# A change to a kernel

A Trainium2 kernel in Tile for eight cores. Each change is traced through the code before it is run; then its result is given, and at the end why.

## The inputs

From the reference program:

~~~python
kernel_name = 'mk_macaron_d1_jaxref_r4_07f131'
~~~

The reference program's inputs, by name, type and shape, before any split over the cores:

~~~text
L0_attn_x: bfloat16 [4, 1024, 256]
L0_attn_ln1_w: bfloat16 [256]
L0_attn_ln2_w: bfloat16 [256]
L0_attn_wq: bfloat16 [256, 256]
L0_attn_wk: bfloat16 [256, 256]
L0_attn_wv: bfloat16 [256, 256]
L0_attn_wo: bfloat16 [256, 256]
L0_attn_wi: bfloat16 [256, 16]
L0_attn_bi: bfloat16 [16]
L0_attn_wf: bfloat16 [256, 16]
L0_attn_bf: bfloat16 [16]
L0_attn_w_gate: bfloat16 [256, 704]
L0_attn_w_up: bfloat16 [256, 704]
L0_attn_w_down: bfloat16 [704, 256]
L0_ffn_gate_W: bfloat16 [8, 256]
L0_ffn_gate_b: bfloat16 [8]
L0_ffn_wi_W: bfloat16 [1024, 256]
L0_ffn_wi_b: bfloat16 [1024]
L0_ffn_wo_W: bfloat16 [256, 1024]
L0_ffn_wo_b: bfloat16 [256]
L0_ffn_lora_A: bfloat16 [8, 4, 256]
L0_ffn_lora_B: bfloat16 [8, 1024, 4]
~~~

## The kernel

This version passes the check below.

~~~python
from contextlib import ExitStack
from concourse import bass, mybir
F32 = mybir.dt.float32
BF = mybir.dt.bfloat16
F16 = mybir.dt.float16
I32 = mybir.dt.int32
U32 = mybir.dt.uint32
A = mybir.AluOpType
AF = mybir.ActivationFunctionType
NEG = -1.0e30
def input_shard_spec():
    return {"L0_attn_x": (("core_a", "core_b"), "hbm", None)}
def kernel(tc, ins, outs):
    nc = tc.nc
    V, S, G, T = nc.vector, nc.scalar, nc.gpsimd, nc.tensor
    i_ = lambda k: ins["L0_" + k]
    with ExitStack() as es:
        cp = es.enter_context(tc.tile_pool(name="cp", bufs=1))
        wk = es.enter_context(tc.tile_pool(name="wk", bufs=2))
        psu = es.enter_context(tc.tile_pool(name="psu", bufs=1, space=bass.MemoryType.PSUM))
        ps = es.enter_context(tc.tile_pool(name="ps", bufs=2, space=bass.MemoryType.PSUM))
        def C(shape, dt, name):
            return cp.tile(shape, dt, name=name)
        U = psu.tile([128, 4, 512], F32, name="U")
        def PT(dt=F32, name="tr"):
            return ps.tile([128, 512 if dt == F32 else 1024], dt, name=name, tag="tr")
        def PD(name="dn"):
            return ps.tile([128, 512], F32, name=name, tag="dn")
        S.preload_act_table_set("natural_log_exp_and_others")
        x_in = C([128, 4, 256], BF, "x_in")
        xv = i_("attn_x").rearrange("a (s p) d -> p (a s) d", p=128)
        ga_n = C([40, 256], BF, "ga_n")
        wi_n = C([128, 8, 256], BF, "wi_n")
        wiv = i_("ffn_wi_W").rearrange("(t p) d -> p t d", p=128)
        bias_n = C([4, 128], BF, "bias_n")
        gb_r = C([1, 40], BF, "gb_r")
        lbX = C([32, 4096], BF, "lbX")
        lbs = i_("ffn_lora_B").rearrange("e f r -> e (f r)")
        biasR = C([128, 128], BF, "biasR")
        wo_n = C([128, 2, 1024], BF, "wo_n")
        wov = i_("ffn_wo_W").rearrange("(t p) f -> p t f", p=128)
        wob = C([128, 256], BF, "wob")
        bif = C([1, 32], BF, "bif")
        nc.sync.dma_start(out=x_in[:, 0:2, :], in_=xv[:, 0:2, :])
        S.dma_start(out=wi_n[:, 0:4, :], in_=wiv[:, 0:4, :])
        nc.sync.dma_start(out=ga_n[0:8, :], in_=i_("ffn_gate_W")[:, :])
        nc.sync.dma_start(out=ga_n[8:40, :], in_=i_("ffn_lora_A").rearrange("e r d -> (e r) d"))
        V.memset(gb_r[:], 0.0)
        nc.sync.dma_start(out=gb_r[0:1, 0:8], in_=i_("ffn_gate_b").rearrange("(o e) -> o e", o=1))
        nc.sync.dma_start(out=x_in[:, 2:4, :], in_=xv[:, 2:4, :])
        S.dma_start(out=wi_n[:, 4:8, :], in_=wiv[:, 4:8, :])
        wib = i_("ffn_wi_b").rearrange("(b t p) -> b t p", b=4, t=2)
        V.memset(biasR[:], 0.0)
        for b in range(4):
            nc.sync.dma_start(out=biasR[32 * b:32 * b + 2, :], in_=wib[b])
        for r in range(4):
            nc.sync.dma_start(out=lbX[8 * r:8 * r + 8, 0:4093], in_=lbs[:, r:r + 4093])
        nc.sync.dma_start(out=wo_n[:], in_=wov)
        nc.sync.dma_start(out=bias_n[0:2, :], in_=i_("attn_ln1_w").rearrange("(t p) -> t p", p=128))
        nc.sync.dma_start(out=bias_n[2:4, :], in_=i_("attn_ln2_w").rearrange("(t p) -> t p", p=128))
        nc.sync.dma_start(out=wob[:], in_=i_("ffn_wo_b").rearrange("(o d) -> o d", o=1).to_broadcast([128, 256]))
        nc.sync.dma_start(out=bif[0:1, 0:16], in_=i_("attn_bf").rearrange("(o e) -> o e", o=1))
        nc.sync.dma_start(out=bif[0:1, 16:32], in_=i_("attn_bi").rearrange("(o e) -> o e", o=1))
        def ldw(nm, cols):
            t = C([128, 2, cols], BF, "n_" + nm)
            nc.sync.dma_start(out=t[:], in_=i_("attn_" + nm).rearrange("(k p) c -> p k c", p=128))
            return t
        wf_n = ldw("wf", 16)
        wi_a = ldw("wi", 16)
        wk_n = ldw("wk", 256)
        wv_n = ldw("wv", 256)
        wq_n = ldw("wq", 256)
        wo_a = C([128, 2, 256], BF, "wo_a")
        for k in range(2):
            for g2 in range(2):
                for hg in range(2):
                    r0 = hg * 128 + k * 64 + g2 * 32
                    p0 = g2 * 64 + hg * 32
                    nc.sync.dma_start(out=wo_a[p0:p0 + 32, k, :], in_=i_("attn_wo")[r0:r0 + 32, :])
        wg_n = ldw("w_gate", 704)
        wu_n = ldw("w_up", 704)
        wd = C([128, 6, 256], BF, "wd")
        nc.sync.dma_start(out=wd[:, 0:4, :], in_=i_("attn_w_down")[0:512, :].rearrange("(t p) d -> p t d", p=128))
        nc.sync.dma_start(out=wd[0:96, 4:6, :], in_=i_("attn_w_down")[512:704, :].rearrange("(t p) d -> p t d", p=96))
        ones = C([128, 128], BF, "ones")
        zer = C([128, 272], BF, "zer")
        V.memset(ones[:], 1.0)
        V.memset(zer[:], 0.0)
        eps5 = C([128, 1], F32, "eps5")
        V.memset(eps5[:], 1e-5)
        eps6 = C([128, 1], F32, "eps6")
        V.memset(eps6[:], 1e-6)
        eps11 = C([128, 1], F32, "eps11")
        V.memset(eps11[:], 1e-11)
        mhalf = C([128, 2], F32, "mhalf")
        V.memset(mhalf[:], -0.5)
        par = C([128, 2, 4], F32, "par")
        V.memset(par[:, 0, :], 0.0)
        V.memset(par[:, 1, :], 1.0)
        pin = [C([128, 2, 5], F32, f"pin{h}") for h in range(2)]
        for h in range(2):
            V.memset(pin[h][:], 0.0)
        V.memset(pin[0][:, :, 0], 1.0)
        p_i = C([128, 1], I32, "p_i")
        G.iota(p_i[:], [[0, 1]], base=0, channel_multiplier=1)
        fr = C([128, 128], F32, "fr")
        G.iota(fr[:], [[1, 128]], base=0, channel_multiplier=0, allow_small_or_imprecise_dtypes=True)
        er = C([128, 4, 8, 4], F32, "er")
        G.iota(er[:], [[0, 4], [1, 8], [0, 4]], base=0, channel_multiplier=0, allow_small_or_imprecise_dtypes=True)
        lbc = C([32, 4, 8, 4], F32, "lbc")
        G.iota(lbc[:], [[0, 4], [1, 8], [8, 4]], base=0, channel_multiplier=0, allow_small_or_imprecise_dtypes=True)
        jf = C([128, 8, 64], F32, "jf")
        G.iota(jf[:], [[1, 8], [0, 64]], base=0, channel_multiplier=0, allow_small_or_imprecise_dtypes=True)
        tf = C([128, 8, 64], F32, "tf")
        G.iota(tf[:], [[0, 8], [1, 64]], base=0, channel_multiplier=0, allow_small_or_imprecise_dtypes=True)
        rp = C([128, 16, 16], F32, "rp")
        G.iota(rp[:], [[1, 16], [0, 16]], base=0, channel_multiplier=0, allow_small_or_imprecise_dtypes=True)
        p_f = C([128, 1], F32, "p_f")
        V.tensor_copy(p_f[:], p_i[:])
        ident16 = C([128, 128], F16, "ident16")
        V.tensor_scalar(ident16[:], fr[:], p_f[:, 0:1], None, A.is_equal)
        ident = C([128, 128], BF, "ident")
        V.tensor_copy(ident[:], ident16[:])
        ci = C([128, 6], I32, "ci")
        cf = C([128, 6], F32, "cf")
        V.tensor_scalar(ci[:, 0:1], p_i[:], 7, None, A.bitwise_and)
        V.tensor_scalar(ci[:, 1:2], p_i[:], 4, 1, A.arith_shift_right, A.bitwise_and)
        V.tensor_scalar(ci[:, 2:3], p_i[:], 3, 1, A.arith_shift_right, A.bitwise_and)
        V.tensor_scalar(ci[:, 3:4], p_i[:], 63, None, A.bitwise_and)
        V.tensor_scalar(ci[:, 4:5], p_i[:], 5, None, A.arith_shift_right)
        V.tensor_scalar(ci[:, 5:6], p_i[:], 31, None, A.bitwise_and)
        V.tensor_copy(cf[:], ci[:])
        j8, b16, b8, s64, cgi, p31 = [cf[:, i:i + 1] for i in range(6)]
        sel_lb = C([32, 128], BF, "sel_lb")
        V.tensor_scalar(sel_lb[:], lbc[:].rearrange("p a e r -> p (a e r)"), p_f[0:32, 0:1], None, A.is_equal)
        onesbd = C([128, 2, 256], BF, "onesbd")
        V.tensor_scalar(onesbd[:], jf[:, 0:2, :].unsqueeze(2).to_broadcast([128, 2, 4, 64]), p31, None, A.is_equal)
        nspl = C([128, 1], F32, "nspl")
        hj = C([128, 1], F32, "hj")
        c32 = C([128, 1], F32, "c32")
        onejf = C([128, 8, 64], BF, "onejf")
        maskneg = C([128, 8, 64], BF, "maskneg")
        maskHG = C([128, 2, 64], BF, "maskHG")
        selneg = C([128, 2, 64], BF, "selneg")
        cgm = C([128, 4, 64], BF, "cgm")
        oh32 = C([128, 32], BF, "oh32")
        repsel = C([128, 2, 128], BF, "repsel")
        rmask = C([128, 64], F32, "rmask")
        em = C([128, 2], F32, "em")
        em34 = C([128, 2, 17], F32, "em34")
        Vbd = [C([128, 4, 8, 2, 17], BF, f"Vbd{h}") for h in range(2)]
        gx = [C([128, 2, 34, 5], F32, f"gx{h}") for h in range(2)]
        dCm = [C([128, 2, 34, 5], F32, f"dCm{h}") for h in range(2)]
        def late_consts():
            V.tensor_scalar(nspl[:], b8, -1.0, None, A.mult)
            V.scalar_tensor_tensor(hj[:], b16, 8.0, j8, A.mult, A.add)
            V.scalar_tensor_tensor(c32[:], cgi, 8.0, j8, A.mult, A.add)
            V.tensor_scalar(em[:], fr[:, 0:2], b16, None, A.is_equal)
            V.tensor_scalar(rmask[:], tf[:, 0, :], 0.0, None, A.is_gt)
            V.tensor_scalar(oh32[:], fr[:, 0:32], c32[:, 0:1], None, A.is_equal)
            V.tensor_scalar(maskHG[:], jf[:, 0:2, :], b16, None, A.is_equal)
            V.tensor_scalar(selneg[:], jf[:, 0:2, :], b16, -1.0, A.is_equal, A.mult)
            V.tensor_scalar(cgm[:], jf[:, 0:4, :], cgi, None, A.is_equal)
            V.tensor_scalar(repsel[:].rearrange("p h (j r) -> p (h j) r", r=16), rp[:], hj[:, 0:1], None, A.is_equal)
            V.tensor_scalar(em34[:], jf[:, 0:2, 0:17], b16, None, A.is_equal)
            V.tensor_scalar(onejf[:], jf[:], j8, None, A.is_equal)
            V.tensor_scalar(maskneg[:], tf[:], s64, NEG, A.is_lt, A.mult)
        gaT = C([128, 2, 40], BF, "gaT")
        lnT = C([128, 4], F32, "lnT")
        wiT = C([128, 2, 8, 128], BF, "wiT")
        lbT = C([128, 8, 128], BF, "lbT")
        woT = C([128, 8, 256], BF, "woT")
        def prep_ga():
            pt = PT(BF)
            T.transpose(pt[:, 0:40], ga_n[:, 0:128], ident[0:40, 0:40])
            T.transpose(pt[:, 40:80], ga_n[:, 128:256], ident[0:40, 0:40])
            V.tensor_copy(gaT[:], pt[:, 0:80].rearrange("p (k c) -> p k c", k=2))
        def prep_wi(h):
            pt = PT(BF)
            pv = pt[:].rearrange("p (k t f) -> p k t f", k=2, t=4)
            for t in range(4):
                for k in range(2):
                    T.transpose(pv[:, k, t, :], wi_n[:, h * 4 + t, k * 128:(k + 1) * 128], ident[:])
            S.copy(wiT[:, 0, h * 4:h * 4 + 4, :], pv[:, 0])
            V.tensor_copy(wiT[:, 1, h * 4:h * 4 + 4, :], pv[:, 1])
        def prep_lb():
            lbv = lbX[:].rearrange("p (f r) -> p f r", r=4)
            for h in range(2):
                pl = PD()
                T.matmul(pl[:], lhsT=sel_lb[:], rhs=lbv[:, h * 512:(h + 1) * 512, 0], start=True, stop=True)
                S.copy(lbT[:, h * 4:h * 4 + 4, :], pl[:].rearrange("p (t f) -> p t f", t=4))
        def prep_wo():
            for h in range(2):
                pt = PT(BF)
                pv = pt[:].rearrange("p (t k d) -> p t k d", t=4, k=2)
                for t in range(4):
                    for k in range(2):
                        T.transpose(pv[:, t, k, :], wo_n[:, k, (h * 4 + t) * 128:(h * 4 + t + 1) * 128], ident[:])
                S.mul(woT[:, h * 4:h * 4 + 2, :], pv[:, 0:2].rearrange("p t k d -> p t (k d)"), 0.5)
                V.tensor_scalar(woT[:, h * 4 + 2:h * 4 + 4, :], pv[:, 2:4].rearrange("p t k d -> p t (k d)"), 0.5, None, A.mult)
        def prep_ln():
            pt = PT(BF)
            T.transpose(pt[:, 0:4], bias_n[:], ident[0:4, 0:4])
            V.tensor_copy(lnT[:], pt[:, 0:4])
        def stats(xt):
            mv = wk.tile([128, 2, 2], F32, name="mv", tag="mv", bufs=4)
            for q, a in enumerate(xt):
                st = wk.tile([128, 6], F32, name="st", tag="st", bufs=4)
                V.bn_stats(st[:], a)
                V.bn_aggr(mv[:, q, :], st[:])
            return mv
        last_exp = [None]
        def rsqrt_act(src, bias, scale=1.0, n=2):
            l = wk.tile([128, 2], F32, name="rl", tag="rl", bufs=4)
            S.activation(l[:, 0:n], src, AF.Ln, bias=bias, scale=scale)
            r = wk.tile([128, 2], F32, name="rr", tag="rr", bufs=8)
            last_exp[0] = S.activation(r[:, 0:n], l[:, 0:n], AF.Exp, scale=-0.5)
            return r
        def rsqrt_pool(src, eps, n=2, scale=None):
            v1 = wk.tile([128, 2], F32, name="v1", tag="v1", bufs=4)
            if scale is None:
                V.tensor_scalar(v1[:, 0:n], src, eps, None, A.add)
            else:
                V.tensor_scalar(v1[:, 0:n], src, scale, eps, A.mult, A.add)
            r = wk.tile([128, 2], F32, name="rr", tag="rr", bufs=8)
            G.tensor_tensor(r[:, 0:n], v1[:, 0:n], mhalf[:, 0:n], A.pow)
            return r
        def transp(src):
            pt = PT(F16)
            pv = pt[:, 0:512].rearrange("p (k r) -> p k r", k=2)
            for q in range(2):
                for k in range(2):
                    T.transpose(pv[:, k, q * 128:(q + 1) * 128], src[:, q, k * 128:(k + 1) * 128], ident16[:])
            return pv
        def tile2(dt, nm, n=256, bufs=2):
            return wk.tile([128, 2, n], dt, name=nm, tag=nm, bufs=bufs)
        def ffn_a(xs, h, act):
            mv = stats([xs[:, 2 * h + q, :] for q in range(2)])
            rs = rsqrt_act(mv[:, :, 1], eps5[:, 0:1]) if act else rsqrt_pool(mv[:, :, 1], 1e-5)
            xn = tile2(F16, "xn")
            for q in range(2):
                V.tensor_scalar(xn[:, q, :], xs[:, 2 * h + q, :], mv[:, q, 0:1], rs[:, q:q + 1], A.subtract, A.mult)
            pv = transp(xn)
            xT = tile2(F16, "xT")
            S.copy(xT[:], pv)
            return xT
        def ffn_router(xT):
            pr = PT()
            prv = pr[:, 0:80].rearrange("p (q c) -> p q c", q=2)
            zm = wk.tile([128, 2, 4, 32], BF, name="zm", tag="zm")
            for q in range(2):
                for k in range(2):
                    T.matmul(prv[:, q, :], lhsT=xT[:, k, q * 128:(q + 1) * 128], rhs=gaT[:, k, :], start=(k == 0), stop=False)
                T.matmul(prv[:, q, :], lhsT=ones[0:1, :], rhs=gb_r[:], start=False, stop=True)
            pz = PT(BF)
            m8 = wk.tile([128, 2, 8], F32, name="m8", tag="m8")
            i8 = wk.tile([128, 2, 8], U32, name="i8", tag="i8")
            idf = wk.tile([128, 2], F32, name="idf", tag="idf")
            for q in range(2):
                V.max(m8[:, q], prv[:, q, 0:8])
            for q in range(2):
                V.max_index(i8[:, q], m8[:, q], prv[:, q, 0:8])
            V.tensor_copy(idf[:], i8[:, :, 0])
            for q in range(2):
                V.scalar_tensor_tensor(zm[:, q], er[:].rearrange("p a e r -> p a (e r)"), idf[:, q:q + 1], prv[:, q, 8:40].unsqueeze(1).to_broadcast([128, 4, 32]), A.is_equal, A.mult)
                T.transpose(pz[:, q * 128:(q + 1) * 128], zm[:, q].rearrange("p a c -> p (a c)"), ident[:])
            zT = wk.tile([128, 256], BF, name="zT", tag="zT")
            V.tensor_copy(zT[:], pz[:, 0:256])
            return zT
        def ffn_up(xT):
            for b in range(4):
                T.matmul(U[:, b, :], lhsT=biasR[32 * b:32 * b + 2, :], rhs=onesbd[32 * b:32 * b + 2].rearrange("p a t -> p (a t)"), start=True, stop=False, skip_group_check=True, tile_position=(32 * b, 0))
            for b in range(4):
                for t in range(2):
                    for k in range(2):
                        T.matmul(U[:, b, t * 256:(t + 1) * 256], lhsT=wiT[:, k, 2 * b + t, :], rhs=xT[:, k, :], start=False, stop=False, skip_group_check=True)
        def ffn_lora(zT):
            it = wk.tile([128, 8, 256], BF, name="it", tag="it")
            for t in range(2):
                for b in range(4):
                    T.matmul(U[:, b, t * 256:(t + 1) * 256], lhsT=lbT[32 * b:32 * b + 32, 2 * b + t, :], rhs=zT[32 * b:32 * b + 32, :], start=False, stop=True, skip_group_check=True, tile_position=(32 * b, 0))
            for b in range(4):
                o = it[:, 2 * b:2 * b + 2, :].rearrange("p t r -> p (t r)")
                if b % 2 == 0:
                    S.activation(o, U[:, b, :], AF.Relu)
                else:
                    V.tensor_scalar(o, U[:, b, :], 0.0, None, A.max)
            return it
        def ffn_down(it, h, out_cb):
            for q in range(2):
                pd = PD()
                for ft in range(8):
                    T.matmul(pd[:, 0:256], lhsT=it[:, ft, q * 128:(q + 1) * 128], rhs=woT[:, ft, :], start=(ft == 0), stop=(ft == 7))
                out_cb(2 * h + q, pd[:, 0:256])
        xres0 = C([128, 4, 256], F32, "xres0")
        x1 = C([128, 4, 256], F32, "x1")
        u = C([128, 4, 256], F32, "u")
        hT = [C([128, 2, 256], F16, f"hT{h}") for h in range(2)]
        def cb0(r, p):
            V.tensor_tensor(x1[:, r, :], p, xres0[:, r, :], A.add)
        xT0 = ffn_a(x_in, 0, True)
        prep_ga()
        zT0 = ffn_router(xT0)
        prep_wi(0)
        prep_wi(1)
        ffn_up(xT0)
        prep_lb()
        it0 = ffn_lora(zT0)
        xT1 = ffn_a(x_in, 1, True)
        prep_wo()
        G.tensor_scalar(wob[:], wob[:], 0.5, None, A.mult)
        for r in range(4):
            G.tensor_tensor(xres0[:, r, :], x_in[:, r, :], wob[:], A.add)
        zT1 = ffn_router(xT1)
        ffn_down(it0, 0, cb0)
        def ln2(h):
            mv = stats([x1[:, 2 * h + q, :] for q in range(2)])
            rh = rsqrt_act(mv[:, :, 1], eps11[:, 0:1], 1.0 + 1e-6)
            ru = rsqrt_act(mv[:, :, 1], eps5[:, 0:1])
            hn = tile2(F16, "hn")
            for q in range(2):
                V.tensor_scalar(hn[:, q, :], x1[:, 2 * h + q, :], mv[:, q, 0:1], rh[:, q:q + 1], A.subtract, A.mult)
            pv = transp(hn)
            S.copy(hT[h][:], pv)
            for q in range(2):
                V.tensor_scalar(u[:, 2 * h + q, :], x1[:, 2 * h + q, :], mv[:, q, 0:1], ru[:, q:q + 1], A.subtract, A.mult)
        ln2(0)
        ffn_up(xT1)
        it1 = ffn_lora(zT1)
        ffn_down(it1, 1, cb0)
        late_consts()
        for h in range(2):
            G.memset(Vbd[h][:], 0.0)
            G.memset(gx[h][:, :, :, 0], 0.0)
        G.memset(dCm[0][:, :, :, 0], 0.0)
        prep_ln()
        wfA = C([128, 2, 2, 2, 8], F16, "wfA")
        bfA = C([1, 2, 2, 8], BF, "bfA")
        for s in range(2):
            for k in range(2):
                G.tensor_tensor(wfA[:, k, :, s, :], wf_n[:, k, :].rearrange("p (g j) -> p g j", g=2), lnT[:, k:k + 1].unsqueeze(2).to_broadcast([128, 2, 8]), A.mult)
            G.tensor_copy(bfA[:, :, s, :], bif[:, 0:16].rearrange("o (g j) -> o g j", g=2))
        def scalew(src, cols, l, nm):
            t = C([128, 2, cols], F16, nm)
            G.tensor_tensor(t[:], src[:], lnT[:, l:l + 2].unsqueeze(2).to_broadcast([128, 2, cols]), A.mult)
            return t
        wi16 = scalew(wi_a, 16, 0, "wi16")
        wkk = scalew(wk_n, 256, 0, "wkk")
        wv = scalew(wv_n, 256, 0, "wv")
        wq = scalew(wq_n, 256, 0, "wq")
        ln2(1)
        fs = [C([128, 64], BF, f"fs{h}") for h in range(2)]
        Bst = [C([128, 2, 64], BF, f"Bst{h}") for h in range(2)]
        W = [C([128, 4, 8], F32, f"W{h}") for h in range(2)]
        g = [C([128, 2, 4, 64], F16, f"g{h}") for h in range(2)]
        kw = [C([128, 4, 8, 16], F16, f"kw{h}") for h in range(2)]
        Cl = [C([128, 68, 5], BF, f"Cl{h}") for h in range(2)]
        gp = [C([128, 2, 5], F32, f"gp{h}") for h in range(2)]
        for h in range(2):
            G.memset(gp[h][:], 0.0)
        pfx = [C([128, 2, 5], F32, f"pfx{h}") for h in range(2)]
        def state(h):
            pg = PT()
            for cg in range(4):
                o = pg[32 * cg:32 * cg + 32, 0:64]
                T.matmul(o, lhsT=bfA[:].rearrange("o a b c -> o (a b c)"), rhs=ones[0:1, 0:64], start=True, stop=False, tile_position=(0, 32 * cg))
                for k in range(2):
                    T.matmul(o, lhsT=wfA[:, k].rearrange("p a b c -> p (a b c)"), rhs=hT[h][:, k, 64 * cg:64 * cg + 64], start=False, stop=(k == 1), tile_position=(0, 32 * cg))
            nz = wk.tile([128, 64], F32, name="nz", tag="nz")
            V.tensor_scalar(nz[:], pg[:, 0:64], -1.0, 40.0, A.mult, A.min)
            ez = wk.tile([128, 64], F32, name="ez", tag="ez")
            S.activation(ez[:], nz[:], AF.Exp)
            Lz = wk.tile([128, 64], F32, name="Lz", tag="Lz")
            S.activation(Lz[:], ez[:], AF.Ln, bias=1.0)
            Gc = wk.tile([128, 64], F32, name="Gc", tag="Gc")
            V.tensor_tensor_scan(Gc[:], rmask[:], Lz[:], 0.0, A.mult, A.add)
            Ghi = wk.tile([128, 64], BF, name="Ghi", tag="Ghi")
            V.tensor_copy(Ghi[:], Gc[:])
            V.scalar_tensor_tensor(fs[h][:], Ghi[:], nspl[:, 0:1], Gc[:], A.mult, A.add)
            V.tensor_tensor(Bst[h][:], fs[h][:].unsqueeze(1).to_broadcast([128, 2, 64]), maskHG[:], A.mult)
            BDe = wk.tile([128, 32], BF, name="BDe", tag="BDe")
            V.tensor_tensor(BDe[:], oh32[:], fs[h][:, 63:64].to_broadcast([128, 32]), A.mult)
            fsM = wk.tile([128, 4, 64], BF, name="fsM", tag="fsM")
            V.tensor_tensor(fsM[:], fs[h][:].unsqueeze(1).to_broadcast([128, 4, 64]), cgm[:], A.mult)
            pi = PT()
            piv = pi[:, 0:32].rearrange("p (c j) -> p c j", c=4)
            for hg in range(2):
                sl = slice(64 * hg, 64 * hg + 64)
                T.matmul(piv[sl], lhsT=ones[0:1, 0:64], rhs=bif[0:1, 16 + 8 * hg:24 + 8 * hg].unsqueeze(1).to_broadcast([1, 4, 8]), start=True, stop=False, skip_group_check=True, tile_position=(0, 64 * hg))
            for hg in range(2):
                sl = slice(64 * hg, 64 * hg + 64)
                for c in range(4):
                    for k in range(2):
                        T.matmul(piv[sl, c, :], lhsT=hT[h][:, k, 64 * c:64 * c + 64], rhs=wi16[:, k, 8 * hg:8 * hg + 8], start=False, stop=(k == 1), skip_group_check=True, tile_position=(0, 64 * hg))
            ic = wk.tile([128, 4, 8], F32, name="ic", tag="ic")
            V.tensor_scalar(ic[:], piv, -10.0, 10.0, A.max, A.min)
            ie = wk.tile([128, 4, 8], F32, name="ie", tag="ie")
            S.activation(ie[:], ic[:], AF.Exp)
            for hg in range(2):
                sl = slice(64 * hg, 64 * hg + 64)
                G.tensor_copy(Vbd[h][sl, :, :, hg, 16], ie[sl])
            pvv = PD()
            for c in range(4):
                for hg in range(2):
                    sl = slice(64 * hg, 64 * hg + 64)
                    for k in range(2):
                        T.matmul(pvv[sl, c * 128:(c + 1) * 128], lhsT=hT[h][:, k, 64 * c:64 * c + 64], rhs=wv[:, k, hg * 128:(hg + 1) * 128], start=(k == 0), stop=(k == 1), tile_position=(0, 64 * hg))
            for hg in range(2):
                sl = slice(64 * hg, 64 * hg + 64)
                V.tensor_tensor(Vbd[h][sl, :, :, hg, 0:16].rearrange("p c j d -> p (c j) d"), pvv[sl].rearrange("p (c d) -> p c d", d=16), ie[sl].rearrange("p c j -> p (c j)").unsqueeze(2).to_broadcast([64, 32, 16]), A.mult)
            pkk = PD()
            for c in range(4):
                for hg in range(2):
                    sl = slice(64 * hg, 64 * hg + 64)
                    for k in range(2):
                        T.matmul(pkk[sl, c * 128:(c + 1) * 128], lhsT=hT[h][:, k, 64 * c:64 * c + 64], rhs=wkk[:, k, hg * 128:(hg + 1) * 128], start=(k == 0), stop=(k == 1), tile_position=(0, 64 * hg))
            pw = PT()
            T.matmul(pw[:, 0:32], lhsT=Bst[h][:].rearrange("p h s -> p (h s)"), rhs=oh32[:], start=True, stop=False)
            T.matmul(pw[:, 0:32], lhsT=selneg[:].rearrange("p h s -> p (h s)"), rhs=BDe[:], start=False, stop=True)
            S.activation(W[h][:].rearrange("p c j -> p (c j)"), pw[:, 0:32], AF.Exp)
            V.tensor_tensor(kw[h][:].rearrange("p c j e -> p (c j) e"), pkk[:].rearrange("p (c e) -> p c e", e=16), W[h][:].rearrange("p c j -> p (c j)").unsqueeze(2).to_broadcast([128, 32, 16]), A.mult)
            pp = PT()
            for hg in range(2):
                T.matmul(pp[:, hg * 256:(hg + 1) * 256], lhsT=repsel[:, hg, :], rhs=fsM[:].rearrange("p c t -> p (c t)"), start=True, stop=True)
            S.activation(g[h][:].rearrange("p h c t -> p (h c t)"), pp[:], AF.Exp, scale=-1.0)
            for hg in range(2):
                G.tensor_copy(gx[h][:, hg, :, 1:5], g[h][:, hg, :, 63].unsqueeze(1).to_broadcast([128, 34, 4]))
            for hg in range(2):
                pc = PT()
                sl = slice(64 * hg, 64 * hg + 64)
                for c in range(4):
                    for gg in range(4):
                        T.matmul(pc[32 * gg:32 * gg + 32, c * 34:(c + 1) * 34].rearrange("p (j v) -> p j v", j=2), lhsT=kw[h][sl, c, 2 * gg:2 * gg + 2, :].rearrange("p j e -> p (j e)"), rhs=Vbd[h][sl, c, 2 * gg:2 * gg + 2, hg, :], start=True, stop=True, skip_group_check=True, tile_position=(64 * hg, 32 * gg))
                V.tensor_tensor(dCm[h][:, hg, :, 1:5], pc[:, 0:136].rearrange("p (c v) -> p v c", c=4), em34[:].rearrange("p j v -> p (j v)").unsqueeze(2).to_broadcast([128, 34, 4]), A.mult)
            if h:
                G.tensor_copy(dCm[1][:, :, :, 0], Cl[0][:, :, 4].rearrange("p (h v) -> p h v", h=2))
            V.tensor_tensor_scan(Cl[h][:].rearrange("p x k -> p (x k)"), gx[h][:].rearrange("p h v k -> p (h v k)"), dCm[h][:].rearrange("p h v k -> p (h v k)"), 0.0, A.mult, A.add)
        state(0)
        state(1)
        snd = C([128, 68], BF, "snd")
        V.tensor_copy(snd[:], Cl[1][:, :, 4])
        evy = C([128, 8, 68], BF, "evy")
        with tc.collective(replica_groups=[list(range(8))], shared_outs=[evy[:]], sems=1) as cco:
            (recv,) = cco.sems
            inc = cco.remote_dma_broadcast_einops(evy[:], snd[:], remote_sem=recv, repeat="R p f -> S p R f")
            cco.wait_inc(recv, inc, acquire=[evy[:]])
        pid = V.partition_id()
        odd = pid % 2
        prev = (pid // 2) * 2
        pm = C([128, 1], F32, "pm")
        V.tensor_copy(pm[:], par[:, bass.ds(odd, 1), 0])
        kT = [C([128, 2, 256], F16, f"kT{h}") for h in range(2)]
        qT = [C([128, 2, 256], F16, f"qT{h}") for h in range(2)]
        qm = [C([128, 2, 2, 256], F16, f"qm{h}") for h in range(2)]
        qg = [C([128, 2, 256], F16, f"qg{h}") for h in range(2)]
        qf = [C([128, 2, 256], F16, f"qf{h}") for h in range(2)]
        D = [C([128, 4, 8, 64], F16, f"D{h}") for h in range(2)]
        P = [C([128, 4, 8, 64], F16, f"P{h}") for h in range(2)]
        def bulk(h):
            pq = PD()
            for hg in range(2):
                for k in range(2):
                    T.matmul(pq[:, hg * 256:(hg + 1) * 256], lhsT=wkk[:, k, hg * 128:(hg + 1) * 128], rhs=hT[h][:, k, :], start=(k == 0), stop=(k == 1))
            S.copy(kT[h][:].rearrange("p k r -> p (k r)"), pq[:])
            pq = PD()
            for hg in range(2):
                for k in range(2):
                    T.matmul(pq[:, hg * 256:(hg + 1) * 256], lhsT=wq[:, k, hg * 128:(hg + 1) * 128], rhs=hT[h][:, k, :], start=(k == 0), stop=(k == 1))
            S.copy(qT[h][:].rearrange("p k r -> p (k r)"), pq[:])
            for e in range(2):
                V.tensor_scalar(qm[h][:, e], qT[h][:], em[:, e:e + 1], None, A.mult)
            BD = wk.tile([128, 8, 64], BF, name="BD", tag="BD")
            V.tensor_tensor(BD[:], fs[h][:].unsqueeze(1).to_broadcast([128, 8, 64]), onejf[:], A.mult)
            for cg in range(4):
                T.matmul(U[:, cg, :], lhsT=ident[:], rhs=maskneg[:].rearrange("p j t -> p (j t)"), start=True, stop=False)
            for cg in range(4):
                r = slice(32 * cg, 32 * cg + 32)
                T.matmul(U[:, cg, :], lhsT=selneg[r].rearrange("p h s -> p (h s)"), rhs=BD[r].rearrange("p j t -> p (j t)"), start=False, stop=False, tile_position=(32 * cg, 0))
            for cg in range(4):
                r = slice(32 * cg, 32 * cg + 32)
                T.matmul(U[:, cg, :], lhsT=Bst[h][r].rearrange("p h s -> p (h s)"), rhs=onejf[r].rearrange("p j t -> p (j t)"), start=False, stop=True, tile_position=(32 * cg, 0))
            for cg in range(4):
                S.activation(D[h][:, cg].rearrange("p j t -> p (j t)"), U[:, cg, :], AF.Exp)
            V.tensor_tensor(qg[h][:].rearrange("p k r -> p (k r)"), qT[h][:].rearrange("p k r -> p (k r)"), g[h][:].rearrange("p h c t -> p (h c t)"), A.mult)
            psc = [PD(), PD(), PT(), PT()]
            for c in range(4):
                for hg in range(2):
                    for gg in range(4):
                        r = slice(32 * gg, 32 * gg + 32)
                        T.matmul(psc[gg][64 * hg:64 * hg + 64, c * 128:(c + 1) * 128].rearrange("p (e t) -> p e t", e=2), lhsT=kT[h][r, hg, 64 * c:64 * c + 64], rhs=qm[h][r, :, hg, 64 * c:64 * c + 64], start=True, stop=True, skip_group_check=True, tile_position=(32 * gg, 64 * hg))
            for gg in range(4):
                V.tensor_tensor(P[h][:, :, 2 * gg:2 * gg + 2, :].rearrange("p c e t -> p c (e t)"), psc[gg][:].rearrange("p (c x) -> p c x", c=4), D[h][:, :, 2 * gg:2 * gg + 2, :].rearrange("p c e t -> p c (e t)"), A.mult)
            if h:
                V.tensor_copy(pin[1][:, :, 0], pfx[0][:, :, 4])
            G.tensor_copy(gp[h][:, :, 1:5], g[h][:, :, :, 63])
            V.tensor_tensor_scan(pfx[h][:].rearrange("p h k -> p (h k)"), gp[h][:].rearrange("p h k -> p (h k)"), pin[h][:].rearrange("p h k -> p (h k)"), 0.0, A.mult, A.add)
            V.tensor_tensor(qf[h][:].rearrange("p h (c t) -> p h c t", t=64), qg[h][:].rearrange("p h (c t) -> p h c t", t=64), pfx[h][:, :, 0:4].unsqueeze(3).to_broadcast([128, 2, 4, 64]), A.mult)
        bulk(0)
        bulk(1)
        pyv = U[:, :, 0:272].rearrange("p g (s h j v) -> p g s h j v", s=4, h=2, j=2)
        for gg in range(4):
            T.matmul(U[:, gg, 0:272], lhsT=zer[:, 0:128], rhs=zer[:], start=True, stop=False, skip_group_check=True)
        def intra(h):
            for cg in range(4):
                c = 4 * h + cg
                rp_ = slice(64 * (c % 2), 64 * (c % 2) + 64)
                for j in range(8):
                    T.matmul(pyv[rp_, j // 2, c // 2, :, j % 2, :], lhsT=P[h][:, cg, j, :], rhs=Vbd[h][:, cg, j], start=False, stop=False, skip_group_check=True, tile_position=(0, 64 * (c % 2)))
        def inter(h, q_, st_, skip):
            for cg in range(4):
                c = 4 * h + cg
                if c < skip:
                    continue
                rp_ = slice(64 * (c % 2), 64 * (c % 2) + 64)
                for hg in range(2):
                    for gg in range(4):
                        r = slice(32 * gg, 32 * gg + 32)
                        T.matmul(pyv[rp_, gg, c // 2, hg].rearrange("p j v -> p (j v)"), lhsT=q_[h][r, hg, 64 * cg:64 * cg + 64], rhs=st_(h, cg, r, hg), start=False, stop=False, skip_group_check=True, tile_position=(32 * gg, 64 * (c % 2)))
        for h in range(2):
            intra(h)
            inter(h, qg, lambda h, cg, r, hg: Cl[h][r, hg * 34:(hg + 1) * 34, cg], 1)
        Cib = C([128, 68], BF, "Cib")
        V.tensor_scalar(Cib[:], evy[:, bass.ds(prev, 1), :].squeeze(1), pm[:, 0:1], None, A.mult)
        for h in range(2):
            inter(h, qf, lambda h, cg, r, hg: Cib[r, hg * 34:(hg + 1) * 34], 0)
        z = C([128, 4, 256], F32, "z")
        x2 = C([128, 4, 256], F32, "x2")
        x3 = C([128, 4, 256], F32, "x3")
        xres1 = C([128, 4, 256], F32, "xres1")
        pya = U[:, :, 0:272].rearrange("p g (a v) -> p g a v", v=17)
        def post(h):
            den = wk.tile([128, 4, 8], F32, name="den", tag="den")
            S.activation(den[:], pya[:, :, 8 * h:8 * h + 8, 16], AF.Abs)
            dm = wk.tile([128, 4, 8], F32, name="dm", tag="dm")
            V.tensor_scalar(dm[:], den[:], 1.0, None, A.max)
            rd = wk.tile([128, 4, 8], F32, name="rd", tag="rd")
            V.reciprocal(rd[:], dm[:])
            y = tile2(F16, "y")
            for q in range(2):
                V.tensor_tensor(y[:, q].rearrange("p (g a d) -> p g a d", g=4, a=4), pya[:, :, 8 * h + 4 * q:8 * h + 4 * q + 4, 0:16], rd[:, :, 4 * q:4 * q + 4].unsqueeze(3).to_broadcast([128, 4, 4, 16]), A.mult)
            pv = transp(y)
            yT = tile2(F16, "yT")
            S.copy(yT[:], pv)
            ss = wk.tile([128, 2], F32, name="ss", tag="ss")
            for q in range(2):
                r = 2 * h + q
                pw = PD()
                for k in range(2):
                    T.matmul(pw[:, 0:256], lhsT=yT[:, k, q * 128:(q + 1) * 128], rhs=wo_a[:, k, :], start=(k == 0), stop=(k == 1))
                V.tensor_tensor(z[:, r, :], pw[:, 0:256], u[:, r, :], A.add)
                sq = wk.tile([128, 256], BF, name="sq", tag="sq")
                S.activation(sq[:], z[:, r, :], AF.Square, accum_out=ss[:, q:q + 1])
                G.tensor_tensor(x2[:, r, :], z[:, r, :], x1[:, r, :], A.add)
            rr = rsqrt_act(ss[:], eps6[:, 0:1], 1.0 / 256) if h == 0 else rsqrt_pool(ss[:], 1e-6, scale=1.0 / 256)
            hn = tile2(F16, "hn")
            for q in range(2):
                V.tensor_scalar(hn[:, q, :], z[:, 2 * h + q, :], rr[:, q:q + 1], None, A.mult)
            pv = transp(hn)
            h2T = tile2(F16, "h2T")
            S.copy(h2T[:], pv)
            return h2T
        h2T0 = post(0)
        with tc.issue_after(last_exp[0].ins):
            S.preload_act_table_set("silu_and_others")
        h2T1 = post(1)
        wg = scalew(wg_n, 704, 2, "wg")
        wu = scalew(wu_n, 704, 2, "wu")
        fo = [0, 128, 256, 384, 512, 608]
        def mlp(h, h2T):
            mt = wk.tile([128, 6, 256], BF, name="mt", tag="mt")
            for pr in range(3):
                n = 128 if pr < 2 else 96
                bg, bu = (2 * pr) % 4, (2 * pr + 1) % 4
                for w, b in ((wg, bg), (wu, bu)):
                    for t in range(2):
                        f0 = fo[2 * pr + t]
                        for k in range(2):
                            T.matmul(U[0:n, b, t * 256:(t + 1) * 256], lhsT=w[:, k, f0:f0 + n], rhs=h2T[:, k, :], start=(k == 0), stop=(k == 1))
                sg = wk.tile([128, 512], BF, name="sg", tag="sg", bufs=3)
                S.activation(sg[0:n, :], U[0:n, bg, :], AF.Silu)
                V.tensor_tensor(mt[0:n, 2 * pr:2 * pr + 2, :].rearrange("p t r -> p (t r)"), U[0:n, bu, :], sg[0:n, :], A.mult)
            for q in range(2):
                r = 2 * h + q
                pd = PD()
                for t in range(6):
                    n = 128 if t < 4 else 96
                    T.matmul(pd[:, 0:256], lhsT=mt[0:n, t, q * 128:(q + 1) * 128], rhs=wd[0:n, t, :], start=(t == 0), stop=(t == 5))
                V.tensor_tensor(x3[:, r, :], pd[:, 0:256], x2[:, r, :], A.add)
                G.tensor_tensor(xres1[:, r, :], x3[:, r, :], wob[:], A.add)
        fin = C([128, 4, 256], BF, "fin")
        allo = [C([128, 8, 512], BF, f"allo{r}") for r in range(2)]
        ov = outs[0].rearrange("b (h s p) d -> s p (b h) d", h=2, p=128)
        def cb1(r, p):
            V.tensor_tensor(fin[:, r, :], p, xres1[:, r, :], A.add)
        def gather(h):
            with tc.collective(replica_groups=[list(range(8))], shared_outs=[allo[h][:]], sems=1) as cco:
                inc = cco.remote_dma_broadcast_einops(allo[h][:], fin[:, 2 * h:2 * h + 2, :].rearrange("p q d -> p (q d)"), remote_sem=cco.sems[0], repeat="R p f -> S p R f")
                cco.wait_inc(cco.sems[0], inc, acquire=[allo[h][:]])
            for q in range(2):
                nc.sync.dma_start(out=ov[2 * h + q], in_=allo[h][:, :, q * 256:(q + 1) * 256])
        mlp(0, h2T0)
        xT0 = ffn_a(x3, 0, False)
        zT0 = ffn_router(xT0)
        mlp(1, h2T1)
        ffn_up(xT0)
        it0 = ffn_lora(zT0)
        xT1 = ffn_a(x3, 1, False)
        zT1 = ffn_router(xT1)
        ffn_down(it0, 0, cb1)
        ffn_up(xT1)
        gather(0)
        it1 = ffn_lora(zT1)
        ffn_down(it1, 1, cb1)
        gather(1)
~~~

## The check

Each version is built for the chip and then run in the instruction-level simulator with its race detector on. The run must end, and the outputs must be finite and agree with the reference within bounds. A version can fail by a data race, a semaphore race, a deadlock, NaN or inf, wrong values, a read of memory that it has not written, or a refusal by the build. The simulator fills memory that was never written with NaN and refuses most reads of bytes that still belong to an earlier tile. Tile gives a tile its slot at its first write; tiles of one tag take their slots in the order in which the code first writes them, while other ready work may be reordered; a deadlock over slots is found when the kernel is built. The race detector takes semaphore waits and drains, with what follows from them, as order. Queue order serves between TensorE's matmuls and transposes, except in the row-tile case below; on another engine it does not order a compute instruction's write after an earlier compute instruction's read, whatever the distance. It also counts as data races, when nothing orders them, two engines on one PSUM bank and 32-partition quadrant, reads included; two matmuls from different row tiles of one tiling mode into one bank and quadrant; and two Pool instructions in which different Q7 cores both read or both write the same 16 partitions, the cores being counted from each operand's start partition. A wait on an engine's compute instruction covers its earlier compute instructions. Most reads of SBUF or PSUM bytes last written under another tensor's name are refused, padding included.

## Change 1, to the kernel above

~~~diff
--- before.py
+++ after.py
@@ -51,8 +51,7 @@
         S.dma_start(out=wi_n[:, 4:8, :], in_=wiv[:, 4:8, :])
         wib = i_("ffn_wi_b").rearrange("(b t p) -> b t p", b=4, t=2)
         V.memset(biasR[:], 0.0)
-        for b in range(4):
-            nc.sync.dma_start(out=biasR[32 * b:32 * b + 2, :], in_=wib[b])
+        nc.sync.dma_start(out=biasR[:].rearrange("(b x) f -> b x f", b=4)[:, 0:2, :], in_=wib)
         for r in range(4):
             nc.sync.dma_start(out=lbX[8 * r:8 * r + 8, 0:4093], in_=lbs[:, r:r + 4093])
         nc.sync.dma_start(out=wo_n[:], in_=wov)
@@ -105,36 +104,37 @@
         G.iota(p_i[:], [[0, 1]], base=0, channel_multiplier=1)
         fr = C([128, 128], F32, "fr")
         G.iota(fr[:], [[1, 128]], base=0, channel_multiplier=0, allow_small_or_imprecise_dtypes=True)
-        er = C([128, 4, 8, 4], F32, "er")
-        G.iota(er[:], [[0, 4], [1, 8], [0, 4]], base=0, channel_multiplier=0, allow_small_or_imprecise_dtypes=True)
         lbc = C([32, 4, 8, 4], F32, "lbc")
         G.iota(lbc[:], [[0, 4], [1, 8], [8, 4]], base=0, channel_multiplier=0, allow_small_or_imprecise_dtypes=True)
         jf = C([128, 8, 64], F32, "jf")
         G.iota(jf[:], [[1, 8], [0, 64]], base=0, channel_multiplier=0, allow_small_or_imprecise_dtypes=True)
+        er = C([128, 4, 8, 4], F32, "er")
+        G.iota(er[:], [[0, 4], [1, 8], [0, 4]], base=0, channel_multiplier=0, allow_small_or_imprecise_dtypes=True)
         tf = C([128, 8, 64], F32, "tf")
         G.iota(tf[:], [[0, 8], [1, 64]], base=0, channel_multiplier=0, allow_small_or_imprecise_dtypes=True)
         rp = C([128, 16, 16], F32, "rp")
         G.iota(rp[:], [[1, 16], [0, 16]], base=0, channel_multiplier=0, allow_small_or_imprecise_dtypes=True)
-        p_f = C([128, 1], F32, "p_f")
-        V.tensor_copy(p_f[:], p_i[:])
-        ident16 = C([128, 128], F16, "ident16")
-        V.tensor_scalar(ident16[:], fr[:], p_f[:, 0:1], None, A.is_equal)
-        ident = C([128, 128], BF, "ident")
-        V.tensor_copy(ident[:], ident16[:])
-        ci = C([128, 6], I32, "ci")
-        cf = C([128, 6], F32, "cf")
-        V.tensor_scalar(ci[:, 0:1], p_i[:], 7, None, A.bitwise_and)
-        V.tensor_scalar(ci[:, 1:2], p_i[:], 4, 1, A.arith_shift_right, A.bitwise_and)
-        V.tensor_scalar(ci[:, 2:3], p_i[:], 3, 1, A.arith_shift_right, A.bitwise_and)
-        V.tensor_scalar(ci[:, 3:4], p_i[:], 63, None, A.bitwise_and)
-        V.tensor_scalar(ci[:, 4:5], p_i[:], 5, None, A.arith_shift_right)
-        V.tensor_scalar(ci[:, 5:6], p_i[:], 31, None, A.bitwise_and)
-        V.tensor_copy(cf[:], ci[:])
-        j8, b16, b8, s64, cgi, p31 = [cf[:, i:i + 1] for i in range(6)]
-        sel_lb = C([32, 128], BF, "sel_lb")
-        V.tensor_scalar(sel_lb[:], lbc[:].rearrange("p a e r -> p (a e r)"), p_f[0:32, 0:1], None, A.is_equal)
-        onesbd = C([128, 2, 256], BF, "onesbd")
-        V.tensor_scalar(onesbd[:], jf[:, 0:2, :].unsqueeze(2).to_broadcast([128, 2, 4, 64]), p31, None, A.is_equal)
+        with tc.manual_schedule(engines={mybir.EngineType.DVE}):
+            p_f = C([128, 1], F32, "p_f")
+            V.tensor_copy(p_f[:], p_i[:])
+            ident16 = C([128, 128], F16, "ident16")
+            V.tensor_scalar(ident16[:], fr[:], p_f[:, 0:1], None, A.is_equal)
+            ident = C([128, 128], BF, "ident")
+            V.tensor_copy(ident[:], ident16[:])
+            ci = C([128, 6], I32, "ci")
+            cf = C([128, 6], F32, "cf")
+            V.tensor_scalar(ci[:, 0:1], p_i[:], 7, None, A.bitwise_and)
+            V.tensor_scalar(ci[:, 1:2], p_i[:], 4, 1, A.arith_shift_right, A.bitwise_and)
+            V.tensor_scalar(ci[:, 2:3], p_i[:], 3, 1, A.arith_shift_right, A.bitwise_and)
+            V.tensor_scalar(ci[:, 3:4], p_i[:], 63, None, A.bitwise_and)
+            V.tensor_scalar(ci[:, 4:5], p_i[:], 5, None, A.arith_shift_right)
+            V.tensor_scalar(ci[:, 5:6], p_i[:], 31, None, A.bitwise_and)
+            V.tensor_copy(cf[:], ci[:])
+            j8, b16, b8, s64, cgi, p31 = [cf[:, i:i + 1] for i in range(6)]
+            sel_lb = C([32, 128], BF, "sel_lb")
+            V.tensor_scalar(sel_lb[:], lbc[:].rearrange("p a e r -> p (a e r)"), p_f[0:32, 0:1], None, A.is_equal)
+            onesbd = C([128, 2, 256], BF, "onesbd")
+            V.tensor_scalar(onesbd[:], jf[:, 0:2, :].unsqueeze(2).to_broadcast([128, 2, 4, 64]), p31, None, A.is_equal)
         nspl = C([128, 1], F32, "nspl")
         hj = C([128, 1], F32, "hj")
         c32 = C([128, 1], F32, "c32")
~~~

### Trace

1. The diff, hunk by hunk.
 - Hunk 1: four loads of `biasR[32 * b:32 * b + 2, :]` from `wib[b]` become one load. Its destination is `biasR[:].rearrange("(b x) f -> b x f", b=4)[:, 0:2, :]` and its source is all of `wib`.
 - Hunk 2a: tile `er` and its `iota` move after `jf`; shapes and arguments are the same.
 - Hunk 2b: the VectorE constants from `p_f` to `onesbd` are wrapped in `tc.manual_schedule(engines={mybir.EngineType.DVE})`; the statements themselves keep their order.
 - No PSUM bank, no pool tag and no explicit semaphore is touched.

2. Hunk 1, shapes. `wib` is `"(b t p) -> b t p"` with b=4, t=2, so p=128 and the source is [4, 2, 128]. The destination view of [128, 128] is [4, 32, 128], cut to [4, 2, 128]. Shapes agree, and both sides move 1024 bf16 elements. Both dtypes are as in the earlier four loads, so no cast is introduced on the sync queue.

3. Hunk 1, the pattern in numbers. A row of `biasR` is 128 elements, 256 bytes. In flat terms the destination is [[32*128, 4], [128, 2], [1, 128]]. The first dimension steps 32 partitions and the second steps one whole row, meaning one partition. The earlier form had a two-partition first dimension and one free dimension per load, so this is a new kind of operand.

4. Is such an operand read as flat indices by a DMA? The Trainium skill, on DMA Bandwidth & Descriptors, says an SBUF-side pattern whose non-leading dimension steps whole partitions builds and runs but mis-addresses: the partition comes from dim 0 only and later steps stay inside that partition's row. The page exempts a destination walked through a DGE shape register. Nothing printed here uses such a register; the slice is static. Its advice is separate DMAs, which is what the removed loop was.

5. Running the load under that rule.
 - b=0, x=0: partition 0, bytes 0 to 255 of the `biasR` row receive `wib[0,0]`, as intended.
 - b=0, x=1: the step of 128 elements stays in partition 0, so bytes 256 to 511 from the tensor's start receive `wib[0,1]`. The row is only 256 bytes long, so this is past the tensor. Partition 1 receives nothing.
 - b=1: partition 32 is right for x=0, and partition 33 gets nothing.
 - b=3: partition 96 is right, and partition 97 gets nothing.
 So rows 1, 33, 65 and 97 keep the zeros of `V.memset(biasR[:], 0.0)`. They are written memory, hence finite, not NaN.

6. Who reads those rows? `ffn_up` does `T.matmul(U[:, b, :], lhsT=biasR[32 * b:32 * b + 2, :], rhs=onesbd[32 * b:32 * b + 2]...)`. `onesbd` is one where `jf[:, 0:2]` equals `p31`, so row 32b selects the t=0 half of columns (0 to 255) and row 32b+1 selects the t=1 half (256 to 511). With row 32b+1 zero, the bias vanishes from feature tiles 2b+1, namely 1, 3, 5 and 7. Half of the hidden units lose `ffn_wi_b` before the ReLU, in both FFN passes and both halves h. If that bias input is not zero, the outputs move.

7. Where does the spill land? 256 bytes per partition on partitions 0, 32, 64 and 96 go to whatever lies after `biasR` in the partition. The printed code does not name the neighbour. If it is loaded later by another DMA, such as `wo_n` on the same sync queue, queue order does not order the two writes; if it was written earlier, its values are spoilt. Either could also be reported as a race or as an access past the tensor, depending on how accesses are tracked.

8. Is the memset still before the load? Both write `biasR`, and the recorded access of the view covers the tensor's rows, so Tile puts a wait between VectorE and the DMA. The matmul reads the same tensor and waits for the load. Merging four DMAs into one removes three completions and no ordering that anything else needs.

9. Hunk 2a. Is `er` written before its first read? `ffn_router` reads `er[:]` in `scalar_tensor_tensor`, much later in the code, and Tile's dependency on the `iota` still holds. `jf` and `lbc` are independent of `er`. All these instructions only write SBUF, each from partition 0, so each Q7 core writes its own partitions of different tiles. Closed by the separate tiles from `C(...)`, each written from partition 0.

10. Hunk 2b. Could a fixed VectorE order form a cycle? The block waits on `p_i`, `fr`, `lbc` and `jf`, all GpSimd iotas that wait for no VectorE result. In code order, `p_f` precedes `ident16`, `ident16` precedes `ident`, the six `ci` writes precede `cf`, and `cf` precedes `onesbd`. Every producer stands before its consumer. The bufs=1 pool gives each name its own tile, so no slot is awaited. No cycle appears in the printed lines.

11. Does the wrapper drop same-engine waits? The `ident16` scalar `p_f[:, 0:1]` is a VectorE read-after-write, and so are `cf` from `ci` and `p31` from `cf`. Only an order is named, with no critical section, so Tile's tracking should still emit semaphores. How `manual_schedule` works inside is not shown, so nothing is concluded against it. The names `j8` to `p31` remain Python variables after the block.

12. Weighing. Moving `er` and fixing the VectorE order close. The merged `biasR` load does not: its second dimension walks partitions, and the stated addressing leaves rows 32b+1 zero on every schedule. The fault is certain under that rule and finite, so wrong values rank first, with a race or a bounds report from the spill as possible earlier signs. A simulator that takes the pattern as flat indices would let it pass, which keeps some chance open. Forecast: the outputs will probably differ from the reference through the lost half of `ffn_wi_b`.

Verdict before the run: it gives wrong values (chance of passing: 35 in 100).

### Result

The version read memory that it had not written, or went out of bounds.

~~~text
concourse.bass_interp.WorkerFailure: Worker process crashed during simulation: 1 (exit code 1), 2 (exit code 1), 3 (exit code 1), 4 (exit code 1), 5 (exit code 1), 6 (exit code 1), 7 (exit code 1), 8 (exit code 1)
Worker 1 raised ValueError: biasR_114: access pattern [[4096, 4], [1, 256]] at element offset 0, with 2-byte elements, spans bytes [0, 512) of each partition, counted from the tensor's first byte there, but the tensor's bytes there are [0, 256). On trn2 a run past the end does not wrap into the next partition: it lands on whatever is allocated after the tensor in the same one. Keep the access inside the tensor, or allocate one tensor that covers the whole range
(The other workers' errors are in this exception's `raised`, and on stderr.)
~~~

## Trying a fix

Steps 3 to 5 and 7 already found this fault. The message confirms them for `biasR_114`: its pattern [[4096, 4], [1, 256]] carries the merged step of one row, so it spans bytes [0, 512) of each partition, where the tensor's own bytes are only [0, 256).

~~~diff
--- before.py
+++ after.py
@@ -52,5 +52,6 @@
         wib = i_("ffn_wi_b").rearrange("(b t p) -> b t p", b=4, t=2)
         V.memset(biasR[:], 0.0)
-        nc.sync.dma_start(out=biasR[:].rearrange("(b x) f -> b x f", b=4)[:, 0:2, :], in_=wib)
+        for b in range(4):
+            nc.sync.dma_start(out=biasR[32 * b:32 * b + 2, :], in_=wib[b])
         for r in range(4):
             nc.sync.dma_start(out=lbX[8 * r:8 * r + 8, 0:4093], in_=lbs[:, r:r + 4093])
~~~

Each load now names two consecutive partitions through dim 0 and stays within the 256 bytes of a row, so rows 32b+1 receive their bias and nothing spills; these four loads are the ones that passed before. The moved `er` and the fixed VectorE order stay, and have not yet been run to the end. A deadlock or a new race from that order is the remaining risk, but every producer precedes its consumer in the block and the iotas wait for no VectorE result. Chance of passing: 88 in 100.

The patched version passed the check.

The passing run confirms that the merged load was the only thing the check refused in this version. The loop of four loads cures the fault; it adds no order beyond what the kernel had. It gives up hunk 1, the merging into one DMA, and keeps the moved `er` and the `tc.manual_schedule` block, which passed together and were not tested alone. The patched version was not run on a chip.

## Why change 1 failed

The deciding rule is on the Trainium skill's page on DMA: on the SBUF side the partition comes from dim 0 only, and a later step stays inside that partition's row. Before the change each load's dim 0 was the two adjacent partitions `32 * b:32 * b + 2`, and the loop, not an access pattern, made the jump of 32 partitions. A chip would be harmed (not run): by the same page the merged load builds and runs, and mis-addresses as step 5 traces.

The trace in hindsight. Steps 3 to 5 found the line, the rule and the right bytes: "bytes 256 to 511", "past the tensor". Step 12 ranked the outcomes wrongly. It held that "wrong values rank first, with a race or a bounds report from the spill as possible earlier signs". Step 5's own numbers favour the bounds report: a run past the row can be seen from the operand of the DMA alone, before `ffn_up` reads anything. The check also refuses most reads of bytes last written under another tensor's name, so a spill that was the last write to a neighbour's bytes could be refused when that neighbour is read. A spill that ended quietly in finite outputs was the less likely course.

Step 8's "the recorded access of the view covers the tensor's rows" was assumed, not shown. Step 7's neighbour never came into play. Step 12 left open that the simulator takes flat indices; the message shows that it holds to the rule quoted in step 4.

Steps 9 to 11 raised nothing against the moved `er` or the `tc.manual_schedule` block; the patched version leaves both in place and passes.

To carry over. When several per-partition-group DMAs are merged into one through a rearranged SBUF view, take the start offset within the row, add step times (count - 1) for every dimension after the first, add one element, and compare that span with the tensor's elements per partition. If it exceeds them, expect a refusal of that DMA before any wrong value is read. A destination walked through a DGE shape register is the exemption that step 4 names.
